# A change to a kernel

A Trainium2 kernel in raw Bass. Each change is traced through the code before it is run; then its result is given, and at the end why.

## The inputs

From the reference program:

~~~python
kernel_name = 'mk_xattn_ffn_d1_seqx_r2_4f4bd9'
~~~

The reference program's inputs, by name, type and shape:

~~~text
x: float32 [8, 512, 2048]
ctx_4096: float32 [8, 512, 2048]
L0_ffn_A_w: float32 [512, 2048]
L0_ffn_B_w: float32 [2048, 512]
L0_ffn_Wq_w: float32 [16, 2048]
L0_ffn_keys: float32 [64, 16]
~~~

## The kernel

This version passes the check below. Parts that the changes do not touch are left out, as marked.

~~~python
from contextlib import ExitStack
import numpy as np
import concourse.bass as bass
from concourse import mybir
F32 = mybir.dt.float32
F32R = mybir.dt.float32r
ALU = mybir.AluOpType
ACT = mybir.ActivationFunctionType
B, L, D = 8, 512, 2048
P = 128
CH = 512
GPB = D // CH
GROUPS = B * GPB
LT = L // P
CT = CH // P
# ... lines 16 to 18 left out
NFFN, EXPERTS, RANK, RDIM, TOPE = 512, 64, 8, 16, 16
# ... lines 20 to 25 left out
RING = 4
ROWS = np.concatenate([np.arange(P), 511 - np.arange(P), 255 - np.arange(P), 256 + np.arange(P)])
LAST_ROW = P
def transform_tables():
    H = L // 2
    p = np.arange(P)
    cos, sin, pi = np.cos, np.sin, np.pi
    def alt(n):
        return 1.0 - 2.0 * (n % 2)
    cyc = [2 * p, 2 * p + 1]
    neg = [8 * p + 1, 8 * p + 5]
    fwd = []
    for par in range(2):
        th = 2 * pi * np.outer(p + 0.5, cyc[par]) / L
# ... lines 40 to 46 left out
    for par in range(2):
        near = 2 * pi * np.outer(p + 0.5, neg[par]) / (2 * L)
        far = 2 * pi * np.outer(255 - p + 0.5, neg[par]) / (2 * L)
# ... lines 50 to 54 left out
    for par in range(2):
# ... lines 56 to 58 left out
        if par == 0:
            even[0] = alt(np.arange(P + 1)) / L
            odd[0] = 0.0
            even -= even[:, P:]
# ... lines 63 to 93 stand in the diff
    neg_cos, neg_sin = ([both(fn, neg[par], 2 * L) for par in range(2)] for fn in (cos, sin))
    for half, n in enumerate((p, 255 - p)):
        cyc_cos[0][half][0] /= 2
# ... lines 97 to 107 left out
def build_program(nc, x, ctx, a_w, b_w, wq_w, keys, tables, out):
    with ExitStack() as st:
        place = [st]
        def sb(name, shape, dt=F32):
            return place[0].enter_context(nc.sbuf_tensor(name, shape, dt))
# ... lines 113 to 117 left out
        def sem(name):
            return st.enter_context(nc.semaphore(name))
# ... lines 120 to 126 left out
        xfs, v_cyc, v_neg = [None, None], [None, None], [None, None]
        xfs[0], half_fold, stat_in = sb("xf0", [P, 4, CH]), sb("half_fold", [P, 4, CH]), sb("stat_in", [P, LT, CH])
        xfs[1], vf = sb("xf1", [P, 4, CH]), sb("vf", [P, 4, CH])
        fwd, v_last = sb("fwd", [P, 13, P]), sb("v_last", [P, CH])
        v_cyc[0], v_neg[0] = sb("v_cyc0", [P, 6, CH]), sb("v_neg0", [P, 6, CH])
        p_f, lags = sb("p_f", [P, 4, CH]), sb("lags", [P, L])
# ... lines 133 to 140 stand in the diff
        ones, rstd, shift = sb("ones", [P, 2]), sb("rstd", [P, LT]), sb("shift", [P, LT])
        consts = sb("consts", [P, 1 + 2 * LT])
        top, exp_top = sb("top", [P, CT, 16]), sb("exp_top", [P, CT, TOPK])
        neg_max, exp_sum, inv_sum = sb("neg_max", [P, CT]), sb("exp_sum", [P, CT]), sb("inv_sum", [P, CT])
        evac_ps = [ps(f"evac{s}", [P, CH]) for s in range(2)]
        lag_ps = [ps(f"lag{s}", [P, L]) for s in range(2)]
        pair_ps = ps("pair", [P, 4, CH])
# ... lines 148 to 159 left out
        scores, rest = sb("scores", [P, EXPERTS]), sb("rest", [P, EXPERTS])
# ... lines 161 to 166 left out
        z_ps, sc_ps, zt_ps = ps("z", [P, NFFN]), ps("score_sums", [P, 512]), ps("zt", [P, KN, P])
        out_ps = [ps(f"out{n}", [P, 512]) for n in range(2)]
# ... lines 169 to 176 stand in the diff
        consts_set, squares_summed = sem("consts_set"), sem("squares_summed")
        x_loaded = [sem(f"x_loaded{n}") for n in range(2)]
        v_loaded, last_loaded, normed = sem("v_loaded"), sem("last_loaded"), sem("normed")
        v1_loaded = sem("v1_loaded")
# ... lines 181 to 191 stand in the diff
        small_loaded, xin_loaded, out_stored = sem("small_loaded"), sem("xin_loaded"), sem("out_stored")
        cin_loaded, c_added = sem("cin_loaded"), sem("c_added")
        part_loaded = [sem(f"part_loaded{n}") for n in range(PARTS)]
        part_hi, part_lo, pool_low = sem("part_hi"), sem("part_lo"), sem("pool_low")
# ... lines 196 to 215 left out
        def at_group(arr, k, r, off):
# ... lines 217 to 223 stand in the diff
            return isinstance(i, int) and i == n
# ... lines 225 to 228 left out
        def evac_wt(i, n):
            return 12 * i + 4 + n - (8 if is_step(i, GROUPS) else 0)
# ... lines 231 to 236 left out
        def prod_x(i, n):
            return n if is_step(i, 0) else 6 * i - 4 + n
        def prod_w(i, n):
# ... lines 240 to 252 stand in the diff
        NORM_STEPS = LT + 1
# ... lines 254 to 261 left out
        HALVES = (slice(0, D // 2), slice(D // 2, D))
# ... lines 263 to 290 left out
        def _(sp):
# ... lines 292 to 306 left out
            sp.dma_start(fwd[:].rearrange("p n m -> p (n m)"), tables["fwd"]).then_inc(fwd_loaded, 16)
            sp.dma_start(ones[:], tables["ones"]).then_inc(fwd_loaded, 16)
            load_last(-1, 1, 0)
            load_stat(-1, 0, stat_in[:], stat_loaded)
# ... lines 311 to 317 stand in the diff
                if is_step(i, 0):
                    sp.wait_ge(stat_used, LT * 2)
                    load_stat(-1, 1, stat_in[:], stat_loaded)
                if i + 2 < GROUPS:
# ... lines 322 to 328 stand in the diff
                    if not is_step(i, 1):
                        sp.wait_ge(evac_ready, evac_neg(i, 3) + 1)
# ... lines 331 to 422 left out
        def _(pe):
            def split_mm(out, lhs_hi, lhs_lo, rhs_hi, rhs_lo, start, stop):
                nc.tensor.matmul(out, lhs_hi, rhs_hi, start=start, stop=False)
                nc.tensor.matmul(out, lhs_hi, rhs_lo, start=False, stop=False)
                return nc.tensor.matmul(out, lhs_lo, rhs_hi, start=False, stop=stop)
# ... lines 428 to 456 left out
            def body(k, r, a, b, f, s):
# ... lines 458 to 468 left out
                def x_spectrum(n):
# ... lines 470 to 478 left out
                    for part, (t, fold) in enumerate(((4, 0), (1, 3)) if n == 0 else ((2, 2), (3, 1))):
                        last = nc.tensor.matmul(pair_ps[:, 2 * n + part, :], fwd[:, t, :], xfs[i % 2][:, fold, :], start=True, stop=True)
                    last.then_inc(pair_ready, 1)
                def ctx_negacyclic(blocks):
                    for n in blocks:
# ... lines 484 to 488 left out
                        first, second = (3, 1) if n % 2 == 0 else (0, 2)
                        nc.tensor.matmul(evac_ps[n % 2][:], fwd[:, t, :], v[:, first, :], start=True, stop=False)
# ... lines 491 to 503 stand in the diff
                def turn_weights():
                    if is_step(i, 1):
                        pe.wait_ge(tables_loaded, 16 * 4)
                    if is_step(i, GROUPS):
# ... lines 508 to 519 stand in the diff
                        for t in range(CT):
                            last = nc.tensor.transpose(turned(l)[:, t * P:(t + 1) * P], pick[:, t, l * P:(l + 1) * P], ident[:])
                        last.then_inc(evac_ready, 1)
# ... lines 523 to 540 left out
                def second_corr():
                    for t in (2, 3):
                        pe.wait_ge(corr_summed, corr_at(i, t - 2, 1))
                        for row in (0, 2, 3):
                            lag_share(t, row)
                        lag_share(t, 1).then_inc(lag_ready, 1)
                def weights_spectrum(n):
# ... lines 548 to 569 stand in the diff
                    return nc.tensor.matmul(pair_ps[:, bank, :], back[:, 3 * bank + n, :], r_f[:, row, :], start=n == 0, stop=n == 2)
# ... lines 571 to 589 left out
                if b:
                    for n in range(4):
# ... lines 592 to 607 stand in the diff
                        out_row(bank, 0)
                        out_row(bank, 1)
# ... lines 610 to 684 left out
        def _(dve):
            held = [0]
            def hold(sem_, value):
                dve.wait_ge(sem_, value)
                nc.vector.memset(pace[:, held[0] % 32:held[0] % 32 + 1], 0.0)
                held[0] += 1
            def statistics(src, q, n, tiles=range(LT)):
                for j in tiles:
                    op = nc.vector.bn_stats(bn_x[:, j, q, :], src[:, j, :])
                    if n is not None:
                        op.then_inc(stat_used, 1)
# ... lines 696 to 757 left out
            def tile_normalizer(t):
# ... lines 759 to 766 left out
                nc.vector.scalar_tensor_tensor(rstd2[:, col], root2, 1.5, near2, ALU.add, ALU.mult).then_inc(norm2_ready, 1)
                dve.wait_ge(norm2_ready, 2 * t + 1)
                nc.vector.scalar_tensor_tensor(shift2[:, col], mean2[:, 0:1], -1.0, rstd2[:, col],
                                               ALU.mult, ALU.mult).then_inc(norm2_ready, 1)
# ... lines 771 to 786 stand in the diff
                        if is_step(i, 0):
                            dve.wait_ge(fwd_loaded, 32)
# ... lines 789 to 791 left out
                def add_constant():
                    dve.wait_ge(dc_scaled, i + 1)
                    dve.wait_ge(prod_ready, prod_x(i, 0) + 1)
                    dc = v_cyc[cur][0:1, 0, :]
                    nc.vector.tensor_tensor(dc, dc, lag_ps[0][0:1, :], ALU.add).then_inc(dc_ready, 1)
                def cosine_sums(tiles):
                    for second in (0, 1):
                        for t in tiles:
                            cos_in = e[:, t, 0:2 * P].rearrange("p (s n) -> p s n", n=P)[:, :, 1:]
                            cos_ps, sin_ps = (lag_ps[t % 2][:, h * 2 * P:(h + 1) * 2 * P].rearrange("p (s n) -> p s n", n=P)[:, :, 1:]
                                              for h in range(2))
                            if not second:
                                dve.wait_ge(cos_copied, CT * i + t + 1)
                                op = nc.vector.tensor_tensor(cos_ps, cos_in, sin_ps, ALU.add)
                            else:
                                dve.wait_ge(lag_folded, corr_at(i, t, 0))
                                op = nc.vector.tensor_tensor(sin_ps, cos_in, sin_ps, ALU.subtract)
                            op.then_inc(lag_folded, 1)
                def half_sums(tiles, stages):
                    for second in stages:
                        for t in tiles:
                            high = lag_ps[t % 2][:].rearrange("p (h s n) -> p h s n", s=2, n=P)[:, :, 0, :]
                            low, total = (e[:, t, h * 2 * P:(h + 1) * 2 * P].rearrange("p (h n) -> p h n", n=P) for h in (1, 0))
                            if not second:
                                dve.wait_ge(low_copied, CT * i + t + 1)
                                op = nc.vector.tensor_tensor(total, high, low, ALU.add)
                            else:
                                dve.wait_ge(corr_summed, corr_at(i, t, 0))
                                op = nc.vector.tensor_tensor(low, high, low, ALU.subtract)
                            op.then_inc(corr_summed, 1)
                def sums_of(tiles):
                    cosine_sums(tiles)
                    half_sums(tiles, (0, 1))
                def topk(t, stage):
                    if stage == 0:
# ... lines 827 to 863 stand in the diff
                        statistics(stat_in, 2, 2, (1,))
                if is_step(i, 0):
                    dve.wait_ge(stat_loaded, 16)
                    statistics(stat_in, 0, 0)
                if a:
                    for n in range(2):
# ... lines 870 to 895 stand in the diff
                    dve.wait_ge(stat_loaded, 64)
                    statistics(r_f, 3, 3)
                woven = a and b and not is_step(i, 1)
# ... lines 899 to 906 stand in the diff
                if b:
                    for n in range(4):
                        blk = W_BLOCKS[n]
                        dve.wait_ge(pair_ready, pair_w(i, n) + 1)
                        if n == 0:
                            dve.wait_ge(minus_done, 4 * i)
                            dve.wait_ge(evac_act, 6 * i)
# ... lines 914 to 928 stand in the diff
                    tile_low(0, 1)
# ... lines 930 to 934 left out
                    half_statistics(1, 1, 1)
# ... lines 936 to 949 stand in the diff
                    dve.wait_ge(even_copied, i)
                    dve.wait_ge(pair_ready, pair_out(i, 1) + 1)
                    nc.vector.tensor_tensor(att_sb[:, 0:2, :], att_sb[:, 2:4, :], pair_ps[:, 2:4, :], ALU.add)
                    nc.vector.tensor_tensor(att_sb[:, 2:4, :], att_sb[:, 2:4, :], pair_ps[:, 2:4, :], ALU.subtract).then_inc(att_done, 1)
# ... lines 954 to 1053 left out
        def _(act):
# ... lines 1055 to 1098 left out
            def norm_tile(t, slot):
                act.wait_ge(norm2_ready, 2 * t + 2)
                col = bass.ds(t, 1)
                nc.scalar.activation(xn[:], rows[slot][:], ACT.Identity, bias=shift2[:, col],
                                     scale=rstd2[:, col]).then_inc(xn_ready, 1)
# ... lines 1104 to 1108 left out
            def body(k, r, a, b, f, s):
                i = 4 * k + 3 + r
                cur, before = (r + 1) % 2, r % 2
# ... lines 1112 to 1117 left out
                def copy_even():
# ... lines 1119 to 1121 left out
                    nc.scalar.activation(att_sb[:, 2:4, :], pair_ps[:, 0:2, :], ACT.Copy).then_inc(even_copied, 1)
                def weigh(g, t):
# ... lines 1124 to 1133 stand in the diff
                        nc.scalar.activation(e[:, t, 0:2 * P], lag_ps[t % 2][:, 0:2 * P], ACT.Copy).then_inc(cos_copied, 1)
                    for t in tiles:
                        act.wait_ge(lag_folded, corr_at(i, t, 1))
                        nc.scalar.activation(e[:, t, 2 * P:L].rearrange("p (h n) -> p h n", n=P),
# ... lines 1138 to 1147 stand in the diff
                    if b and not is_step(i, 1):
                        act.wait_ge(prod_ready, prod_w(i - 1, 3) + 1)
                    for part in range(2):
# ... lines 1151 to 1158 left out
                if a:
                    for part in range(2):
                        evac_from(part, evac_cyc(i, 2 + part), v_cyc[cur][:, 3 + part, :])
                    if is_step(i, 1):
                        last_exponentials()
                        evac_from(0, evac_neg(i, 0), v_neg[cur][:, 0, :])
                    for n in range(2):
                        minus(v_cyc[cur][:, 3 * n + 2, :], v_cyc[cur][:, 3 * n, :], 6 * i + 2 * n + 1)
# ... lines 1167 to 1182 stand in the diff
                    nc.scalar.activation(lag_ps[0][0:1, :], v_last[0:1, :], ACT.Copy, scale=float(L)).then_inc(dc_scaled, 1)
                    minus(v_neg[cur][:, 2, :], v_neg[cur][:, 0, :], 6 * i + 5)
# ... lines 1185 to 1193 stand in the diff
                    root(k + 2)
# ... lines 1195 to 1204 stand in the diff
                if i + 2 < GROUPS and r == 3:
                    norm_inputs(k, r, 2)
                    norm(k, r, 2, range(LT))
                if is_step(i, GROUPS):
# ... lines 1209 to 1212 left out
                    act.wait_ge(lag_ready, CT * GROUPS)
                    part_high(2)
                    act.wait_ge(prod_ready, prod_w(i, 1) + 1)
                    norm_tile(0, 0)
# ... lines 1217 to 1235 stand in the diff
                    for t in (2, 3):
                        top_exp(i, t)
# ... lines 1238 to 1244 stand in the diff
                    for q in range(3):
# ... lines 1246 to 1306 left out
        def _(pool):
# ... lines 1308 to 1318 left out
            def end_fold_x(g):
# ... lines 1320 to 1322 left out
                nc.gpsimd.tensor_tensor(xf[:, 2:4, :], half_fold[:, 0:4:2, :], half_fold[:, 1:4:2, :], ALU.subtract).then_inc(x_ready, 1)
            def begin_fold_v(g):
                pool.wait_ge(v_loaded, 16 * g)
                pool.wait_ge(x_ready, g + 1)
# ... lines 1327 to 1335 stand in the diff
                nc.gpsimd.tensor_tensor(dst, prod[:, slot, 0:2, :], prod[:, slot, 2:4, :], ALU.add).then_inc(add_done, 1)
            def fold_w(g, t):
                pool.wait_ge(weighted, CT * g + t + 1)
                lag = e[:, t, :].rearrange("p (s h n) -> p s h n", h=2, n=P)
                up, down = lag[:, :, 0, 1:], lag[:, :, 1, 1:]
# ... lines 1341 to 1351 stand in the diff
                done = 3 * (m - 2)
                pool.wait_ge(norm_step, NORM_STEPS * m + 1)
                nc.gpsimd.tensor_tensor(off, mean, near_mean[:], ALU.add).then_inc(var_step, 1)
# ... lines 1355 to 1360 left out
            def normalizers(m):
                mv, y = norm_x
                near, root = y[:, :, 0], y[:, :, 1]
# ... lines 1364 to 1390 left out
            first = prod[:, 1, :, :]
# ... lines 1392 to 1396 left out
            second = r_f[:, 4:8, :]
# ... lines 1398 to 1401 left out
            def body(k, r, a, b, f, s):
# ... lines 1403 to 1406 left out
                if f and b:
# ... lines 1408 to 1418 stand in the diff
                    add_half(1, 0, 1, 0)
                if a:
                    if not is_step(i, 0):
                        pool.wait_ge(lag_ready, CT * i)
# ... lines 1423 to 1438 left out
                if b:
                    if not is_step(i, 1):
                        pool.wait_ge(pair_ready, pair_out(i - 1, 1) + 1)
# ... lines 1442 to 1449 stand in the diff
                if is_step(i, GROUPS - 1):
                    add_half(0, 0, 0, 1)
                if is_step(i, GROUPS):
# ... lines 1453 to 1464 stand in the diff
                    for h in range(2):
# ... lines 1466 to 1488 left out
def kernel(**inputs):
# ... lines 1490 to 1495 left out
    for name in _INS:
        a = _np.ascontiguousarray(laid_out(name, _np.asarray(inputs[name])))
        arrays[f"in_{name}_dram"] = a
        args.append(nc.dram_tensor(f"in_{name}_dram", a.shape, _mybir.dt.from_np(a.dtype), kind="ExternalInput").ap())
# ... lines 1500 to 1506 left out
~~~

## The check

Each version is built for the chip and then run in the instruction-level simulator with its race detector on. The run must end, and the outputs must be finite and agree with the reference within bounds. A version can fail by a data race, a semaphore race, a deadlock, NaN or inf, wrong values, a read of memory that it has not written, or a refusal by the build. The simulator fills memory that was never written with NaN and refuses most reads of bytes that still belong to an earlier tile.

## Change 1, to the kernel above

~~~diff
--- before.py
+++ after.py
@@ -63,31 +63,29 @@
         evens.append(even)
         odds.append(odd)
     lags = [evens[0][:, :P], evens[1][:, :P], odds[1], odds[0][:, 1:P]]
-    near = [p, np.where(p == 0, P, H - p)]
     wts = []
     for par in range(2):
-        for fn in (cos, sin):
-            for half in range(2):
-                f = cyc[par].copy()
-                if par == 0:
-                    f[0] = H
-                m = fn(2 * pi * np.outer(near[half], f) / L)
-                if fn is cos:
-                    m -= 1.0
-                    if half == 0:
-                        m[0] = alt(f) - 1.0
-                elif half == 0:
-                    m[0] = 0.0
-                if par == 0 and fn is sin:
-                    m[:, 0] = 0.0
-                wts.append(m)
+        f = cyc[par].copy()
+        if par == 0:
+            f[0] = H
+        th = 2 * pi * np.outer(p, f) / L
+        c, s = cos(th), sin(th)
+        if par == 0:
+            c -= 1.0
+            c[0] = (cos(pi * f / 2) - 1.0) / 2
+            s[0] = 0.0
+            s[:, 0] = 0.0
+        else:
+            c[0] = 0.5
+            s[0] = sin(pi * f / 2) / 2
+        wts += [c, s]
     for par in range(2):
-        for fn in (cos, sin):
-            for half in range(2):
-                m = fn(2 * pi * np.outer(near[half], neg[par]) / (2 * L))
-                if half == 0 and fn is sin:
-                    m[0] = sin(pi * neg[par] / 2)
-                wts.append(m)
+        near, far = (2 * pi * np.outer(n, neg[par]) / (2 * L) for n in (p, H - p))
+        c, s = [cos(near), cos(far)], [sin(near) - 0.5, sin(far) - 0.5]
+        c_at, s_at = cos(pi * neg[par] / 4), sin(pi * neg[par] / 4)
+        c[0][0], c[1][0] = (c_at + 1.0) / 2, (c_at - 1.0) / 2
+        s[0][0], s[1][0] = s_at / 2 - 0.5, s_at / 2
+        wts += c + s
     def both(fn, f, length):
         return [2.0 * fn(2 * pi * np.outer(f, n + 0.5) / length) / (2 * L) for n in (p, 255 - p)]
     cyc_cos, cyc_sin = ([both(fn, cyc[par], L) for par in range(2)] for fn in (cos, sin))
@@ -133,8 +131,9 @@
         sb("apart", [P, CH])
         e, pick = sb("e", [P, CT, L]), sb("pick", [P, CT, L])
         v_neg[1], v_cyc[1] = sb("v_neg1", [P, 6, CH]), sb("v_cyc1", [P, 6, CH])
-        w_hi, w_lo = sb("w_hi", [P, LT, CH], F32R), sb("w_lo", [P, LT, CH], F32R)
-        wts_hi, wts_lo = sb("wts_hi", [P, 16, P], F32R), sb("wts_lo", [P, 16, P], F32R)
+        w_sb, w_cyc = sb("w_sb", [P, LT, CH]), sb("w_cyc", [P, 4, CH])
+        wts = sb("wts", [P, 12, P])
+        sb("apart2", [P, 20, P])
         prod = sb("prod", [P, 2, 4, CH])
         r_f, back = sb("r_f", [P, 8, CH]), sb("back", [P, 12, P])
         att_sb = sb("att_sb", [P, 4, CH])
@@ -169,8 +168,7 @@
         tp_ps.append(ps("tp2", [P, 4, P]))
         tp_ps.append(zt_ps)
         start_loaded = [sem(f"start_loaded{n}") for n in range(GPB)]
-        tables_loaded, fwd_loaded, tables_split, x0_half = (
-            sem("tables_loaded"), sem("fwd_loaded"), sem("tables_split"), sem("x0_half"))
+        tables_loaded, fwd_loaded, x0_half = sem("tables_loaded"), sem("fwd_loaded"), sem("x0_half")
         stat_loaded, stat_used = sem("stat_loaded"), sem("stat_used")
         stat_summed, near_done, var_step = sem("stat_summed"), sem("near_done"), sem("var_step")
         norm_step, root_done, norm_ready = sem("norm_step"), sem("root_done"), sem("norm_ready")
@@ -181,11 +179,12 @@
         x_half, x_ready, v_half, v_ready = sem("x_half"), sem("x_ready"), sem("v_half"), sem("v_ready")
         evac_ready, evac_act, evac_dve, minus_done = sem("evac_ready"), sem("evac_act"), sem("evac_dve"), sem("minus_done")
         dc_scaled, dc_ready, dc_put = sem("dc_scaled"), sem("dc_ready"), sem("dc_put")
-        w_hi_done, w_lo_done = sem("w_hi_done"), sem("w_lo_done")
+        w_copied, cyc_folded, edges_done = sem("w_copied"), sem("cyc_folded"), sem("edges_done")
         pair_ready, prod_ready, add_done = sem("pair_ready"), sem("prod_ready"), sem("add_done")
         lag_ready, cos_copied, lag_folded, low_copied, corr_summed = (
             sem("lag_ready"), sem("cos_copied"), sem("lag_folded"), sem("low_copied"), sem("corr_summed"))
-        topk_step, exp_done, inv_done, picked = sem("topk_step"), sem("exp_done"), sem("inv_done"), sem("picked")
+        topk_step = [sem(f"topk_step{t}") for t in range(CT)]
+        exp_done, inv_done, picked = sem("exp_done"), sem("inv_done"), sem("picked")
         weighted, w_folded, first_folded = sem("weighted"), sem("w_folded"), sem("first_folded")
         even_copied, att_done, stored = sem("even_copied"), sem("att_done"), sem("stored")
         rows_loaded = [[sem(f"rows_loaded{n}_{h}") for h in range(2)] for n in range(RING)]
@@ -217,7 +216,7 @@
             q, later = quarter(r, off)
             return arr[bass.ds(k + later, 1), :, :, q * CH:(q + 1) * CH].rearrange("o p j c -> (o p) j c")
         def turned(l):
-            return (evac_ps[0][:], pair_ps[:, 2, :], pair_ps[:, 3, :], evac_ps[1][:])[l]
+            return (pair_ps[:, 2, :], evac_ps[0][:], pair_ps[:, 3, :], evac_ps[1][:])[l]
         def left_in(t):
             return evac_ps[t][:] if t < 2 else lag_ps[t - 2][:]
         def is_step(i, n):
@@ -240,13 +239,15 @@
             return 6 * i - 2 + n - (2 if is_step(i, GROUPS) else 0)
         def corr_at(i, t, second):
             return 8 * i + 4 * (t // 2) + 2 * second + t % 2 + 1
-        def topk_at(i, t, stage):
-            return 24 * i + 12 * (t // 2) + 2 * stage + t % 2 + 1
+        def topk_at(i, stage):
+            return 6 * i + stage + 1
         def exp_at(i, t, small):
             return 8 * i + 4 * (t // 2) + 2 * small + t % 2 + 1
         W_BLOCKS = (2, 3, 0, 1)
-        W_FOLDS = 14
-        SPLITS = 2
+        W_FOLDS = 12
+        W_ORDER = (1, 0, 2, 3)
+        W_EDGES = 3
+        CYC_FOLDS = 4
         def folded_of(g, t):
             return first_folded if g == GROUPS - 1 and t < 2 else w_folded
         NORM_OPS = 5
@@ -311,7 +312,7 @@
             sp.dma_start(att_sb[:], at_group(ctx_t, -1, 1, 1)).then_inc(v1_loaded, 16)
             sp.dma_start(lags[:], tables["lags"]).then_inc(tables_loaded, 16)
             sp.dma_start(ident[:], tables["ident"]).then_inc(tables_loaded, 16)
-            sp.dma_start(r_f[:, 0:4, :].rearrange("p n c -> p (n c)"), tables["wts"]).then_inc(tables_loaded, 16)
+            sp.dma_start(wts[:].rearrange("p n m -> p (n m)"), tables["wts"]).then_inc(tables_loaded, 16)
             sp.dma_start(back[:].rearrange("p n m -> p (n m)"), tables["back"]).then_inc(tables_loaded, 16)
             def body(k, r, a, b, f, s):
                 i = 4 * k + 3 + r
@@ -322,7 +323,6 @@
                     sp.wait_ge(pair_ready, pair_x(i, 1) + 1)
                     load_x(k, r, 2)
                 if is_step(i, 1):
-                    sp.wait_ge(tables_split, SPLITS)
                     sp.wait_ge(stat_loaded, 48)
                     load_stat(-1, 3, r_f[:, 0:4, :], stat_loaded)
                 if f:
@@ -491,13 +491,13 @@
                         nc.tensor.matmul(evac_ps[n % 2][:], fwd[:, t + 1, :], v[:, second, :], start=False, stop=True).then_inc(evac_ready, 1)
                 def turn_last():
                     pe.wait_ge(first_folded, W_FOLDS // 2)
-                    for l in (0, 3, 1, 2):
-                        if l == 1:
+                    for l in (1, 3, 0, 2):
+                        if l == 0:
                             pe.wait_ge(att_done, i - 1)
                         for t in (0, 1):
                             nc.tensor.transpose(turned(l)[:, t * P:(t + 1) * P], pick[:, t, l * P:(l + 1) * P], ident[:])
                     pe.wait_ge(w_folded, W_FOLDS * GROUPS - W_FOLDS // 2)
-                    for l in range(LT):
+                    for l in W_ORDER:
                         for t in (2, 3):
                             last = nc.tensor.transpose(turned(l)[:, t * P:(t + 1) * P], pick[:, t, l * P:(l + 1) * P], ident[:])
                         last.then_inc(evac_ready, 1)
@@ -508,12 +508,12 @@
                         turn_last()
                         return
                     pe.wait_ge(w_folded, W_FOLDS * i)
-                    for l in range(LT):
-                        if l == 0 and a:
+                    for l in W_ORDER:
+                        if l == 1 and a:
                             pe.wait_ge(evac_act, 6 * i + 6)
-                        elif l == 1 and a:
+                        elif l == 0 and a:
                             pe.wait_ge(prod_ready, prod_x(i, 1) + 1)
-                        elif l == 1:
+                        elif l == 0:
                             pe.wait_ge(att_done, i - 1)
                         elif l == 3 and a:
                             pe.wait_ge(evac_dve, 2 * i + 2)
@@ -548,22 +548,23 @@
                     blk = W_BLOCKS[n]
                     if n >= 2:
                         pe.wait_ge(prod_ready, prod_w(i, n - 2) + 1)
+                    elif n == 1:
+                        pe.wait_ge(cyc_folded, CYC_FOLDS * i)
                     elif a:
-                        pe.wait_ge(prod_ready, prod_x(i, n) + 1)
-                    elif n == 0:
+                        pe.wait_ge(prod_ready, prod_x(i, 0) + 1)
+                    else:
                         pe.wait_ge(even_copied, i - 1)
-                    else:
-                        pe.wait_ge(att_done, i - 1)
-                    if is_step(i, 1) and n == 0:
-                        pe.wait_ge(tables_split, SPLITS)
-                    cos_in, sin_in = (0, 2) if blk < 2 else (2, 0)
-                    for part, first in sorted(enumerate((cos_in, sin_in)), key=lambda pf: pf[1]):
-                        if n == 0:
-                            pe.wait_ge(w_lo_done, LT * (i - 1) + first + 2)
-                        for h in range(2):
-                            t = 4 * blk + 2 * part + h
-                            last = split_mm(pair_ps[:, 2 * (n % 2) + part, :], wts_hi[:, t, :], wts_lo[:, t, :],
-                                            w_hi[:, first + h, :], w_lo[:, first + h, :], h == 0, h == 1)
+                    if n == 0:
+                        pe.wait_ge(w_copied, LT * i)
+                    for part in range(2):
+                        to = pair_ps[:, 2 * (n % 2) + part, :]
+                        if blk < 2:
+                            last = nc.tensor.matmul(to, wts[:, 2 * blk + part, :], w_cyc[:, (blk + part) % 2 * 2 + part, :],
+                                                    start=True, stop=True)
+                        else:
+                            for h in range(2):
+                                last = nc.tensor.matmul(to, wts[:, 4 * blk - 4 + 2 * part + h, :],
+                                                        w_sb[:, 2 - 2 * part + h, :], start=h == 0, stop=h == 1)
                     last.then_inc(pair_ready, 1)
                 def out_row(bank, n):
                     row = ((5, 7, 0), (4, 6, 1), (5, 7, 2), (4, 6, 3))[bank][n]
@@ -592,16 +593,20 @@
                         weights_spectrum(n)
                         if is_step(i, 1) and n == 1:
                             first_corr()
+                        if a and not is_step(i, 1) and n == 2:
+                            second_corr()
                 if is_step(i, GROUPS):
                     turn_tile(0, 0)
                     turn_tile(0, 1)
-                if a:
+                if is_step(i, 0) or is_step(i, 1):
                     second_corr()
                 if b:
                     pe.wait_ge(prod_ready, prod_w(i, 2) + 1)
+                    pe.wait_ge(add_done, prod_w(i, 0) + 1)
+                    for bank in (0, 1):
+                        out_row(bank, 0)
                     pe.wait_ge(add_done, prod_w(i, 1) + 1)
                     for bank in (0, 1):
-                        out_row(bank, 0)
                         out_row(bank, 1)
                     pe.wait_ge(prod_ready, prod_w(i, 3) + 1)
                     for bank in (2, 3):
@@ -771,16 +776,20 @@
             def body(k, r, a, b, f, s):
                 i = 4 * k + 3 + r
                 cur, before = (r + 1) % 2, r % 2
-                def products(idx, pair, vs, plus_one):
+                def products(idx, pair, vs, cos_plus=0.0, sin_plus=0.0):
                     c_ps, s_ps = (pair_ps[:, 2 * pair + part, :].unsqueeze(1).broadcast_to((P, 2, CH)) for part in range(2))
                     slot = prod[:, pair, :, :]
                     if not (isinstance(idx, int) and idx < 2):
                         dve.wait_ge(add_done, idx - 1)
-                    if plus_one:
-                        nc.vector.scalar_tensor_tensor(slot[:, 0:2, :], c_ps, 1.0, vs[:, 0:2, :], ALU.add, ALU.mult)
+                    if cos_plus:
+                        nc.vector.scalar_tensor_tensor(slot[:, 0:2, :], c_ps, cos_plus, vs[:, 0:2, :], ALU.add, ALU.mult)
                     else:
                         nc.vector.tensor_tensor(slot[:, 0:2, :], c_ps, vs[:, 0:2, :], ALU.mult)
-                    nc.vector.tensor_tensor(slot[:, 2:4, :], s_ps, vs[:, 1:3, :], ALU.mult).then_inc(prod_ready, 1)
+                    if sin_plus:
+                        op = nc.vector.scalar_tensor_tensor(slot[:, 2:4, :], s_ps, sin_plus, vs[:, 1:3, :], ALU.add, ALU.mult)
+                    else:
+                        op = nc.vector.tensor_tensor(slot[:, 2:4, :], s_ps, vs[:, 1:3, :], ALU.mult)
+                    op.then_inc(prod_ready, 1)
                 def evac_sin(n, i=i, cur=cur):
                     dve.wait_ge(evac_ready, evac_neg(i, 2 * n + 1) + 1)
                     if n == 0:
@@ -827,37 +836,42 @@
                         hold(corr_summed, corr_at(i, t, 1))
                         op = nc.vector.max(top[:, t, 0:8], e[:, t, :])
                     elif stage == 1:
-                        dve.wait_ge(topk_step, topk_at(i, t, 0))
+                        dve.wait_ge(topk_step[t], topk_at(i, 0))
                         op = nc.vector.tensor_scalar(neg_max[:, t:t + 1], top[:, t, 0:1], -1.0, None, ALU.mult)
                     elif stage == 2:
                         if is_step(i, 0) and t == 0:
                             dve.wait_ge(normed, 2 * LT)
                         op = nc.vector.match_replace(pick[:, t, :], top[:, t, 0:8], e[:, t, :], NEG)
                     elif stage == 3:
-                        hold(topk_step, topk_at(i, t, 2))
+                        hold(topk_step[t], topk_at(i, 2))
                         op = nc.vector.max(top[:, t, 8:16], pick[:, t, :])
                     elif stage == 4:
-                        dve.wait_ge(topk_step, topk_at(i, t, 3))
+                        dve.wait_ge(topk_step[t], topk_at(i, 3))
                         op = nc.vector.memset(top[:, t, TOPK:16], NEG)
                     else:
                         if t == 0:
                             dve.wait_ge(evac_act, 6 * i + 6)
-                        hold(topk_step, topk_at(i, t, 4))
+                        hold(topk_step[t], topk_at(i, 4))
                         op = nc.vector.match_replace(left_in(t), top[:, t, 8:16], pick[:, t, :], NEG)
-                    op.then_inc(topk_step, 1)
-                def choose(t):
+                    op.then_inc(topk_step[t], 1)
+                def invert_sum(t):
                     dve.wait_ge(exp_done, exp_at(i, t, True))
                     nc.vector.reciprocal(inv_sum[:, t:t + 1], exp_sum[:, t:t + 1]).then_inc(inv_done, 1)
-                    dve.wait_ge(topk_step, topk_at(i, t, 5))
+                def pick_weights(t):
+                    dve.wait_ge(topk_step[t], topk_at(i, 5))
                     nc.vector.scalar_tensor_tensor(e[:, t, :], left_in(t), NEG, e[:, t, :],
                                                    ALU.is_equal, ALU.mult).then_inc(picked, 1)
+                def choose(t):
+                    invert_sum(t)
+                    pick_weights(t)
                 def topk_stages(pair, stages):
                     for stage in stages:
                         for t in pair:
                             topk(t, stage)
                 def choose_last():
-                    topk_stages((2, 3), (4, 5))
+                    topk_stages((2, 3), (4,))
                     for t in (2, 3):
+                        topk(t, 5)
                         choose(t)
                     if is_step(i, 0):
                         evac_sin(0, 1, before)
@@ -870,26 +884,30 @@
                         dve.wait_ge(pair_ready, pair_x(i, n) + 1)
                         dve.wait_ge(evac_act, 6 * i + 2 * n + 2)
                         dve.wait_ge(minus_done, 4 * i + n + 1)
-                        products(prod_x(i, n), n, v_cyc[cur][:, 3 * n:3 * n + 3, :], False)
+                        products(prod_x(i, n), n, v_cyc[cur][:, 3 * n:3 * n + 3, :])
                         if n == 0 and not (is_step(i, 0) or is_step(i, 1)):
                             evac_sin(0)
                     if s and r == 3 and k + 2 == 1:
                         hold(stat_used, LT * (1 + GPB))
                         dve.wait_ge(norm_ready, NORM_OPS)
                         means(1)
-                    if not is_step(i, 1):
+                    if is_step(i, 0):
                         add_constant()
-                    if is_step(i, 0):
                         evac_sin(0)
                         dve.wait_ge(stat_loaded, 32)
                         statistics(stat_in, 1, 1)
                     evac_sin(1)
+                    if not (is_step(i, 0) or is_step(i, 1)):
+                        add_constant()
                 last_step = is_step(i, GROUPS)
                 if b:
-                    for l in range(LT):
-                        dve.wait_ge(w_hi_done, LT * (i - 1) + l + 1)
-                        nc.vector.tensor_tensor(w_lo[:, l, :], turned(l), w_hi[:, l, :].bitcast(F32),
-                                                ALU.subtract).then_inc(w_lo_done, 1)
+                    dve.wait_ge(evac_ready, evac_wt(i, 1) + 1)
+                    dve.wait_ge(w_copied, LT * (i - 1) + 1)
+                    for part in range(2):
+                        if part == 1:
+                            dve.wait_ge(w_copied, LT * i)
+                        for h, op in enumerate((ALU.add, ALU.subtract)):
+                            nc.vector.tensor_tensor(w_cyc[:, 2 * h + part, :], turned(2 * part), w_sb[:, 2 * part + 1, :], op).then_inc(cyc_folded, 1)
                 if is_step(i, 1):
                     add_constant()
                     statistics(stat_in, 2, 2, (2, 3))
@@ -899,8 +917,7 @@
                 if is_step(i, 0):
                     sums_of((0, 1))
                 elif woven:
-                    cosine_sums((0, 1))
-                    half_sums((0, 1), (0,))
+                    sums_of((0, 1))
                 if last_step:
                     tile_normalizer(0)
                     part_low(0)
@@ -914,15 +931,18 @@
                             dve.wait_ge(evac_dve, 2 * i)
                             dve.wait_ge(dc_ready, i)
                         vs = (v_cyc if blk < 2 else v_neg)[before][:, 3 * (blk % 2):3 * (blk % 2) + 3, :]
-                        products(prod_w(i, n), n % 2, vs, blk < 2)
+                        products(prod_w(i, n), n % 2, vs, 1.0 if blk == 0 else 0.0, 0.5 if blk >= 2 else 0.0)
                         if n == 0 and s and r == 3:
                             invert(k + 2)
                         if is_step(i, 1) and n == 1:
                             sums_of((0, 1))
                         elif woven and n == 0:
-                            half_sums((0, 1), (1,))
-                        elif woven and n < 3:
-                            topk(n - 1, 0)
+                            topk_stages((0, 1), (0,))
+                        elif woven and n == 2:
+                            topk(0, 1)
+                            topk(0, 2)
+                            topk(1, 1)
+                            topk(0, 3)
                 if last_step:
                     part_low(1)
                     tile_low(0, 0)
@@ -936,14 +956,34 @@
                     tile_mean(1)
                     tile_normalizer(1)
                 if a:
-                    topk_stages((0, 1), range(1 if woven else 0, 6))
-                    if is_step(i, 0):
-                        dve.wait_ge(stat_loaded, 48)
-                        statistics(stat_in, 2, 2, (0,))
-                    for t in (0, 1):
-                        choose(t)
-                    sums_of((2, 3))
-                    topk_stages((2, 3), range(4))
+                    if woven:
+                        topk(1, 2)
+                        topk(0, 4)
+                        topk(1, 3)
+                        topk(0, 5)
+                        topk(1, 4)
+                        invert_sum(0)
+                        topk(1, 5)
+                        pick_weights(0)
+                        invert_sum(1)
+                        cosine_sums((2, 3))
+                        pick_weights(1)
+                        half_sums((2, 3), (0, 1))
+                        topk_stages((2, 3), (0,))
+                        topk(2, 1)
+                        topk(2, 2)
+                        topk(3, 1)
+                        topk(3, 2)
+                        topk_stages((2, 3), (3,))
+                    else:
+                        topk_stages((0, 1), range(6))
+                        if is_step(i, 0):
+                            dve.wait_ge(stat_loaded, 48)
+                            statistics(stat_in, 2, 2, (0,))
+                        for t in (0, 1):
+                            choose(t)
+                        sums_of((2, 3))
+                        topk_stages((2, 3), range(4))
                 if is_step(i, GROUPS - 1):
                     choose_last()
                 if b:
@@ -1124,10 +1164,13 @@
                     act.wait_ge(inv_done, CT * g + t + 1)
                     act.wait_ge(picked, CT * g + t + 1)
                     nc.scalar.activation(e[:, t, :], e[:, t, :], ACT.Copy, scale=inv_sum[:, t:t + 1]).then_inc(weighted, 1)
-                def middle_copy(g, t):
-                    both = slice(t, t + 2)
-                    act.wait_ge(weighted, CT * g + t + 2)
-                    nc.scalar.activation(pick[:, both, 0:L:2 * P], e[:, both, 2 * P::-2 * P], ACT.Copy).then_inc(folded_of(g, t), 1)
+                def edges(g, tiles):
+                    for t in tiles:
+                        act.wait_ge(weighted, CT * g + t + 1)
+                        first, second, third, fourth = (e[:, t, n * P:n * P + 1] for n in range(4))
+                        nc.scalar.activation(third, third, ACT.Identity, bias=first, scale=-1.0).then_inc(edges_done, 1)
+                        nc.scalar.activation(pick[:, t, P:P + 1], second, ACT.Identity, bias=fourth).then_inc(edges_done, 1)
+                        nc.scalar.activation(pick[:, t, 3 * P:3 * P + 1], fourth, ACT.Identity, bias=second, scale=-1.0).then_inc(edges_done, 1)
                 def lag_copies(tiles):
                     for t in tiles:
                         act.wait_ge(lag_ready, CT * i + t + 1)
@@ -1138,10 +1181,10 @@
                                              lag_ps[t % 2][:].rearrange("p (h s n) -> p h s n", s=2, n=P)[:, :, 1, :],
                                              ACT.Copy).then_inc(low_copied, 1)
                 def big_exp(g, t):
-                    act.wait_ge(topk_step, topk_at(g, t, 2))
+                    act.wait_ge(topk_step[t], topk_at(g, 2))
                     nc.scalar.activation(e[:, t, :], e[:, t, :], ACT.Exp, bias=neg_max[:, t:t + 1]).then_inc(exp_done, 1)
                 def top_exp(g, t):
-                    act.wait_ge(topk_step, topk_at(g, t, 3))
+                    act.wait_ge(topk_step[t], topk_at(g, 3))
                     nc.scalar.activation(exp_top[:, t, :], top[:, t, 0:TOPK], ACT.Exp, bias=neg_max[:, t:t + 1],
                                          accum_out=exp_sum[:, t:t + 1]).then_inc(exp_done, 1)
                 if a:
@@ -1167,16 +1210,19 @@
                         if is_step(i, 1) and n == 0:
                             for t in (2, 3):
                                 weigh(i - 1, t)
+                    if b and not is_step(i, 1):
+                        edges(i - 1, (0, 1))
                 if is_step(i, 0):
                     norm(k, r, 1, range(LT), pick)
                 if b and a:
                     if not is_step(i, 1):
                         for t in (2, 3):
                             weigh(i - 1, t)
-                    middle_copy(i - 1, 2)
                 if a:
                     if not is_step(i, 1):
                         evac_from(0, evac_neg(i, 0), v_neg[cur][:, 0, :])
+                    if b:
+                        edges(i - 1, (2, 3))
                     act.wait_ge(last_loaded, 16 * (i + 1))
                     if not is_step(i, 0):
                         act.wait_ge(picked, CT * (i - 1) + 3)
@@ -1185,9 +1231,9 @@
                     evac_from(0, evac_neg(i, 2), v_neg[cur][:, 3, :])
                     minus(v_neg[cur][:, 5, :], v_neg[cur][:, 3, :], 6 * i + 6)
                 if b:
-                    for l in range(LT):
-                        act.wait_ge(evac_ready, evac_wt(i, l) + 1)
-                        nc.scalar.activation(w_hi[:, l, :], turned(l), ACT.Copy).then_inc(w_hi_done, 1)
+                    for n, l in enumerate(W_ORDER):
+                        act.wait_ge(evac_ready, evac_wt(i, n) + 1)
+                        nc.scalar.activation(w_sb[:, l, :], turned(l), ACT.Copy).then_inc(w_copied, 1)
                 if a:
                     lag_copies((0, 1))
                 if s and r == 3:
@@ -1195,10 +1241,6 @@
                 if i + 2 < GROUPS and r != 3:
                     norm_inputs(k, r, 2)
                     norm(k, r, 2, range(LT))
-                if is_step(i, 0):
-                    act.wait_ge(tables_loaded, 16 * 4)
-                    nc.scalar.activation(wts_hi[:].rearrange("p n m -> p (n m)"),
-                                         r_f[:, 0:4, :].rearrange("p n c -> p (n c)"), ACT.Copy).then_inc(tables_split, 1)
                 if i > 1 and i + 2 < GPB * (B - 1):
                     row_sums(i + 2)
                     row_squares(i + 2)
@@ -1217,19 +1259,21 @@
                     act.wait_ge(first_folded, W_FOLDS // 2)
                     act.wait_ge(w_folded, W_FOLDS * GROUPS - W_FOLDS // 2)
                     part_high(3)
+                if a:
+                    big_exp(i, 0)
                 if b:
                     act.wait_ge(add_done, prod_w(i, 2) + 1)
                     act.wait_ge(dc_ready, i)
                     nc.scalar.activation(r_f[0:1, 0, :], v_cyc[before][0:1, 0, :], ACT.Copy).then_inc(dc_put, 1)
                 if a:
-                    for t in (0, 1):
-                        big_exp(i, t)
+                    big_exp(i, 1)
                     for t in (0, 1):
                         top_exp(i, t)
                     lag_copies((2, 3))
                     for t in (0, 1):
                         weigh(i, t)
-                    middle_copy(i, 0)
+                    if is_step(i, 0):
+                        edges(i, (0, 1))
                 if is_step(i, GROUPS - 1):
                     for t in (2, 3):
                         big_exp(i, t)
@@ -1238,7 +1282,7 @@
                     copy_even()
                     for t in (2, 3):
                         weigh(i, t)
-                    middle_copy(i, 2)
+                    edges(i, range(CT))
                 if is_step(i, GROUPS):
                     act.wait_ge(prod_ready, prod_w(i, 3) + 1)
                     act.wait_ge(dc_put, i)
@@ -1327,9 +1371,10 @@
                 nc.gpsimd.tensor_tensor(half_fold[:, 0:2, :], vf[:, 0:4:2, :], vf[:, 1:4:2, :], ALU.add)
             def middle_fold_v(g):
                 nc.gpsimd.tensor_tensor(half_fold[:, 2:4, :], vf[:, 0:4:2, :], vf[:, 1:4:2, :], ALU.subtract).then_inc(v_half, 1)
-            def end_fold_v(g):
+            def third_fold_v(g):
                 pool.wait_ge(v_half, g + 1)
                 nc.gpsimd.tensor_tensor(vf[:, 0:2, :], half_fold[:, 0:4:2, :], half_fold[:, 1:4:2, :], ALU.add)
+            def end_fold_v(g):
                 nc.gpsimd.tensor_tensor(vf[:, 2:4, :], half_fold[:, 0:4:2, :], half_fold[:, 1:4:2, :], ALU.subtract).then_inc(v_ready, 1)
             def add_products(idx, slot, dst):
                 pool.wait_ge(prod_ready, idx + 1)
@@ -1341,11 +1386,12 @@
                 sums, rests = (pick[:, t, h * 2 * P:(h + 1) * 2 * P].rearrange("p (s n) -> p s n", n=P)[:, :, 1:] for h in range(2))
                 nc.gpsimd.tensor_tensor(sums, up, down, ALU.add).then_inc(folded_of(g, t), 1)
                 nc.gpsimd.tensor_tensor(rests, up, down, ALU.subtract).then_inc(folded_of(g, t), 1)
-                if t % 2 == 1:
-                    both = slice(t - 1, t + 1)
-                    up, down = e[:, both, P:P + 1], e[:, both, 3 * P:3 * P + 1]
-                    nc.gpsimd.tensor_tensor(pick[:, both, P:P + 1], up, down, ALU.add).then_inc(folded_of(g, t), 1)
-                    nc.gpsimd.tensor_tensor(pick[:, both, 3 * P:3 * P + 1], up, down, ALU.subtract).then_inc(folded_of(g, t), 1)
+            def fold_edges(g, t):
+                both, folded = slice(t, t + 2), folded_of(g, t)
+                pool.wait_ge(edges_done, W_EDGES * (CT * g + t + 2))
+                near, far, rest = pick[:, both, 0:L:2 * P], pick[:, both, P:L:2 * P], e[:, both, 2 * P::-2 * P]
+                nc.gpsimd.tensor_tensor(near, far, rest, ALU.add).then_inc(folded, 1)
+                nc.gpsimd.tensor_tensor(far, far, rest, ALU.subtract).then_inc(folded, 1)
             def variance(m):
                 mean, var = norm_x[0][:, :, 0], norm_x[0][:, :, 1]
                 squares, off, off_square = (total_x[:, n, :] for n in range(3))
@@ -1408,11 +1454,14 @@
                     begin_fold_x(i + 1)
                     if not is_step(i, 1):
                         middle_fold_x(i + 1)
+                if b:
+                    fold_edges(i - 1, 0)
                 if s and r == 3 and k + 2 > 1:
                     variance(k + 2)
                 if b:
                     for t in (2, 3):
                         fold_w(i - 1, t)
+                    fold_edges(i - 1, 2)
                 if is_step(i, 1):
                     middle_fold_x(2)
                 if is_step(i, GROUPS):
@@ -1442,8 +1491,10 @@
                     for n in range(4):
                         blk = W_BLOCKS[n]
                         add_products(prod_w(i, n), n % 2, r_f[:, 2 * blk:2 * blk + 2, :])
-                        if n == 1 and f:
+                        if n == 0 and f:
                             middle_fold_v(i + 1)
+                        if n == 2 and f:
+                            third_fold_v(i + 1)
                         if n == 0 and s and r == 3:
                             pool.wait_ge(normed, LT * (i + 2))
                             normalizers(k + 2)
@@ -1453,12 +1504,6 @@
                     add_half(1, 0, 1, 1)
                 if f and not is_step(i, 0):
                     end_fold_v(i + 1)
-                if is_step(i, 0):
-                    pool.wait_ge(tables_split, 1)
-                    nc.gpsimd.tensor_tensor(wts_lo[:].rearrange("p n m -> p (n m)"),
-                                            r_f[:, 0:4, :].rearrange("p n c -> p (n c)"),
-                                            wts_hi[:].rearrange("p n m -> p (n m)").bitcast(F32),
-                                            ALU.subtract).then_inc(tables_split, 1)
             steps(body)
             def tile_step(u, k, r, a, b, f):
                 if later_tile(u):
~~~

### Trace

1. Hunks in order.
 - Host: `wts` shrinks from 16 to 12 blocks, with new row-0 entries.
 - Buffers: `w_hi`, `w_lo`, `wts_hi`, `wts_lo` are replaced by `w_sb`, `w_cyc`, `wts`, `apart2`.
 - Semaphores: `w_copied`, `cyc_folded`, `edges_done`, and one `topk_step` per tile. `tables_split` goes.
 - `turned` swaps the banks of l=0 and l=1. `topk_at`, `W_FOLDS = 12` and `W_ORDER` change.
 - SP: `wts` is loaded directly, and one wait is dropped.
 - PE: turn order, plain fp32 `weights_spectrum`, earlier `second_corr`, split `out_row` waits.
 - DVE: `products` gains two addends, `w_cyc` folds appear, top-k is rewoven, `add_constant` moves.
 - ACT: `edges` replaces `middle_copy`, `w_sb` copies, `big_exp(i, 0)` moves earlier.
 - Pool: `fold_edges`, and `end_fold_v` is split.

2. Space. Removed: 8+8+8+8 = 32 KiB per partition. Added: 8+8+6+10 = 32 KiB. The total is unchanged.

3. Ordinary rows of the cyclic tables. The old code applied cos(p) to w0 and cos(H-p) to w1. For even f, cos(H-p)=cos(p) and sin(H-p)=-sin(p), so w0+w1 and w2-w3 are needed. `w_cyc[:, (blk + part) % 2 * 2 + part, :]` gives 0 and 3 for blk 0. For odd f, w0-w1 and w2+w3 are needed; the index gives 2 and 1. The slots written are `2 * h + part`: 0=w0+w1, 2=w0-w1, 1=w2+w3, 3=w2-w3. They agree.

4. Row 0. Let a=e[0], b=e[256], S=e[128]+e[384], D=e[128]-e[384]. `edges` leaves e[256]=a-b, pick[128]=S, pick[384]=D. `fold_edges` pairs pick (128, 384) with e (256, 0), giving w0=S+a-b, w1=S-a+b, w2=D+a, w3=D-a.
 - Even cosine: 2S·(cos-1)/2, the old value since alt(f)=1.
 - Even sine: 2a·0.
 - Odd cosine: 2(a-b)·0.5. Odd sine: 2D·sin/2.
 - Negacyclic cosine: D·c_at+a.
 - Negacyclic sine: S·s_at-0.5(S+a-b). With `sin_plus` 0.5 times the total of 1, this is S·s_at+b, the old value.
 The addends match: 1.0 for blk 0 only, 0.5 for the sine of blk 2 and 3. Table indices 0..3, 4..7 and 8..11 match the list order.

5. Fold counts. Per group: four `fold_w` of 2, plus two `fold_edges` of 2, make 12. The last group's first half is 4+2=6=`W_FOLDS // 2`, and `w_folded` reaches 12·GROUPS-6. `edges_done` for g=0: 6 after tiles 0,1 and 12 after all, which is `W_EDGES * (CT * g + t + 2)` for t=0 and 2. Step 0 issues edges(0,(0,1)), step 1 issues (2,3), and a middle step issues both pairs for i-1. Step GROUPS-1 adds all four tiles of its own group. The calls for i-1 sit under `if a`, so step GROUPS repeats none.

6. Do `edges` or `fold_edges` race on `e` and `pick`? `fold_w` touches columns 1.. of each block, and edges touch column 0. ACT waits `weighted` before reading. Stage 5, which reads `pick`, precedes `picked`, hence `weighted`. Pool waits `edges_done`, and its second op reads `far` and overwrites it at the same positions in the same partitions. PE waits `w_folded`, so the transposes see finished edges.

7. Turn banks. l=1 (evac0) waits `evac_act`; l=0 (pair bank 2) waits `prod_x(i, 1) + 1` or `att_done`, and this also covers l=2 (bank 3). l=3 keeps `evac_dve`. `turn_last` uses 1,3,0,2 with the wait at 0, and increments come in `W_ORDER`. ACT reads position n after `evac_wt(i, n) + 1`, which matches.

8. `w_cyc` operands. The first part reads `turned(0)` and `w_sb[:, 1]`. Position 1 is l=0 and the first copy is l=1, so `evac_wt(i, 1) + 1` and `w_copied` LT(i-1)+1 suffice for data. Yet ACT's second copy reads `turned(0)`, bank 2, at that same time, unordered with the DVE read. The Trainium skill's PSUM page counts read against read in one bank and quadrant as a collision on silicon. Both accesses only read, so no byte can change in the simulator. Whether its detector reports a read pair is not shown. This stays open as the main risk. The second part waits LT·i and is clear.

9. `weights_spectrum`. n=0 waits all `w_copied` and a free pair 0. n=1 waits `cyc_folded` 4i, so both engines are finished with banks 2 and 3. n=2,3 read `w_cyc` after that wait. DVE rewrites `w_cyc` a step later, after having waited for those matmuls through `pair_ready`. `wts` itself is covered by `pe.wait_ge(tables_loaded, 16 * 4)` at step 1.

10. `out_row`. First rows 5 and 4 come from blk 2, n=0: `prod_w(i, 0) + 1`. Rows 7 and 6 come from blk 3, n=1: the next wait. Banks 0 and 1 are free after `prod_w(i, 2) + 1`.

11. Top-k. Each tile makes six increments per group, so 6i+stage+1 holds. Woven order: tile 0 gets 0; 1,2,3; 4,5, and tile 1 gets 0; 1; 2,3,4,5. Each stage's wait is met by an earlier instruction. `invert_sum` and `pick_weights` each run 0 then 1, so `inv_done` and `picked` keep their meaning. Tile 0's stage 5 still takes `evac_act` before tile 1's, and DVE has waited `w_copied` LT·i, so the evac banks are free.

12. Could the weave deadlock? ACT runs big0, dc_put, big1, top0, top1, `lag_copies((2, 3))`. DVE needs exp_done for inversion, then runs `cosine_sums((2, 3))` before pick 1. ACT's low copies need only those sums, and the later `weigh` gets pick 1. PE's `second_corr` after n=2 needs `corr_summed` for tiles 0,1, which `sums_of` finishes before the W products. big_exp(0) before the `add_done` wait needs stage 2, which depends on no later ACT work, at step 1 also.

13. `add_constant` now follows `evac_sin(1)`. This is safe if PE issues the negacyclic blocks before anything waiting on `dc_ready`; those PE lines are left out. Step 1 already had this order.

14. Pool v fold: begin, middle at n=0, third at n=2, end afterwards. The third waits `v_half`, and its inputs are complete. Any setup call of `end_fold_v` is left out.

15. Removed waits. `tables_split` guarded `r_f` as the staging area for `wts`; `wts` no longer passes through it, so the SP load needs only its remaining waits.

16. Weighing: the algebra, counts and data orders close. The riskiest new access is the DVE read of `turned(0)` beside ACT's copy. Its data is protected by `dve.wait_ge(evac_ready, evac_wt(i, 1) + 1)`, and only a read-read bank rule could fault it. The forecast is a pass, with a bank-conflict report as the first alternative.

Verdict before the run: it passes the check (chance of passing: 68 in 100).

### Result

The version failed with a data race.

~~~text
PsumBankConflict: PSUM bank conflict (core 0): DVE READ(pair) and the earlier Activation READ(pair) both use PSUM bank 6, partitions 0-31, and nothing orders them: the earlier instruction is Activation instruction #72 and engine DVE is only synchronized with Activation instructions through #71.
Prior Instruction I-12357 : ACT Activation wait:S[evac_ready]>=18 out=[dt.float32@w_sb_set:[[2048, 128], [1, 512]]] in=[dt.float32@pair_set+1024:[[2048, 128], [1, 512]], 0, 1, 0] func=ActivationFunctionType.Copy  update:S[w_copied]++1
Current Instruction I-6319 : DVE TensorTensor wait:S[w_copied]>=1 out=[dt.float32@w_cyc_set:[[2048, 128], [1, 512]]] in=[dt.float32@pair_set+1024:[[2048, 128], [1, 512]], dt.float32@w_sb_set+512:[[2048, 128], [1, 512]]] op=AluOpType.add  update:S[cyc_folded]++1
~~~

## Trying a fix

Step 8 found this pair. ACT I-12357 is the second copy, of l=0; DVE I-6319 is the first `w_cyc` fold, waiting only for `w_copied` 1. The repair must count both copies, `LT * (i - 1) + 2`. The second part already waits for `LT * i`.

~~~diff
--- before.py
+++ after.py
@@ -903,5 +903,5 @@
                 if b:
                     dve.wait_ge(evac_ready, evac_wt(i, 1) + 1)
-                    dve.wait_ge(w_copied, LT * (i - 1) + 1)
+                    dve.wait_ge(w_copied, LT * (i - 1) + 2)
                     for part in range(2):
                         if part == 1:
~~~

The copies follow `W_ORDER`, so the count of 2 above the group's base includes the copy of `turned(0)`, and ACT's next copies use other banks. No printed ACT copy waits for `cyc_folded`, so no cycle arises, and neither a total nor an increment changes. The remaining risk is a second fault hidden by the early stop: the moved `add_constant`, the rewoven top-k, or a left-out setup call of `end_fold_v`. Chance of passing: 77 in 100.

The patched version passed the check.

The pass confirms that the higher count orders the DVE fold after ACT's copy of `turned(0)`. The patched version was not run on a chip. It cures the fault and gives up only the overlap of those two reads. "waiting only for `w_copied` 1" leaves out `dve.wait_ge(evac_ready, evac_wt(i, 1) + 1)` on the line before, which the new count makes redundant. The second part needed no mending.

## Why change 1 failed

Two engines on one PSUM bank and quadrant must be ordered, reads included. The rule comes from the message and the Trainium skill's PSUM page.

In the original, `dve.wait_ge(w_hi_done, LT * (i - 1) + l + 1)` put each DVE read of `turned(l)` after ACT's copy of that l.

On a chip (not run), overlapping reads would raise `PSUM_COLLISION` and mostly return wrong data, by that page.

The trace in hindsight. Step 8 found the exact pair, then argued "Both accesses only read, so no byte can change in the simulator" and left the rule open; step 16 ranked it below a pass. The assumption was that a conflict needs a changed byte. The PSUM page that step 8 cited counts reads against reads as a collision, and the check reports the pair as a bank conflict and fails the version.

Step 16's "Its data is protected by" the `evac_ready` wait is true of PE's write but says nothing about ACT. The pass of the patched version fits the row-0 algebra of step 4, the fold counts of step 5 and the `topk_step` counts of step 11.

To carry over. When a change lets VectorE read a PSUM tile that ScalarE also copies, order the two reads; where a VectorE wait on the count of ScalarE's copies gives that order, as `w_copied` does here, the count must include ScalarE's copy from that bank in issue order. Two reads by different engines on one bank and quadrant need an order, in either direction, as much as a write and a read do.
